# A change to a kernel

A Trainium2 kernel in raw Bass. Each change is traced through the code before it is run; then its result is given, and at the end why.

## The inputs

From the reference program:

~~~python
kernel_name = 'mk_seq_postln_d1_jaxref_r8_fe4c9a'
~~~

The reference program's inputs, by name, type and shape:

~~~text
L0_attn_X: float32 [32, 256, 128]
L0_attn_Wq: float32 [2, 8, 128, 16]
L0_attn_Wk: float32 [2, 8, 128, 16]
L0_attn_Wv: float32 [2, 8, 128, 16]
L0_attn_W_G: float32 [2, 128, 128]
L0_attn_W_O: float32 [2, 128, 128]
L0_attn_gn_w: float32 [2, 128]
L0_attn_gn_b: float32 [2, 128]
L0_attn_ln1_w: float32 [2, 128]
L0_attn_ln1_b: float32 [2, 128]
L0_attn_ln2_w: float32 [2, 128]
L0_attn_ln2_b: float32 [2, 128]
L0_attn_ffn_w1: float32 [2, 128, 512]
L0_attn_ffn_b1: float32 [2, 512]
L0_attn_ffn_w2: float32 [2, 512, 128]
L0_attn_ffn_b2: float32 [2, 128]
L0_ffn_ln_g: float32 [128]
L0_ffn_ln_b: float32 [128]
L0_ffn_wq: float32 [128, 128]
L0_ffn_wk: float32 [128, 128]
L0_ffn_wv: float32 [128, 128]
L0_ffn_wo: float32 [128, 128]
L0_ffn_gate_w: float32 [8, 128]
L0_ffn_w1: float32 [8, 128, 512]
L0_ffn_b1: float32 [8, 512]
L0_ffn_w2: float32 [8, 512, 128]
L0_ffn_b2: float32 [8, 128]
~~~

## The kernel

This version passes the check below. Parts that the changes do not touch are left out, as marked.

~~~python
from contextlib import ExitStack
import concourse.bass as bass
from concourse import mybir
F32 = mybir.dt.float32
BF16 = mybir.dt.bfloat16
ALU = mybir.AluOpType
ACT = mybir.ActivationFunctionType
AX = mybir.AxisListType
P = 128
D = 128
FFN = 512
NF = FFN // P
LAYERS = 2
SEQS, L = 32, 256
UNIT = 512
NC = UNIT // P
SPU = UNIT // L
UNITS = SEQS // SPU
TURNS = UNITS // 2
EPS = 1e-5
PARTS = 3
Q_PART = (0, 0, 0, 1, 1, 2)
K_PART = (0, 1, 2, 0, 1, 0)
TERMS = len(Q_PART)
RH, RE = 8, 16
RROWS = TERMS * RE
HEADS = SPU * RH
STACK_DMAS = 2 * TERMS
AH, AE = 32, 4
QUADS = 4
TILES = AH // QUADS
SLOT = 8
EXPERTS = 8
VW = 2 * AE
def flat(t):
    return t.rearrange("p a b -> p (a b)")
def layer_norm_stats(nc, dve, src, bn, mv, halves_done, halves_seen, done, count):
    for c in range(NC):
        last = nc.vector.bn_stats(bn[:, c], src[:, c])
    last.then_inc(halves_done, 1)
    dve.wait_ge(halves_done, count)
    dve.sem_inc(halves_seen, 1)
    for c in range(NC):
        last = nc.vector.bn_aggr(mv[:, c], bn[:, c])
    last.then_inc(done, 1)
def inverse_root(nc, pool, mv, var, rstd, eps, minus_half, stats_done, var_done, done, count):
    pool.wait_ge(stats_done, count)
    nc.gpsimd.tensor_tensor(var[:], mv[:, :, 1], eps[:], ALU.add).then_inc(var_done, 1)
    pool.wait_ge(var_done, count)
    nc.gpsimd.tensor_tensor(rstd[:], var[:], minus_half[:], ALU.pow).then_inc(done, 1)
def normalise(nc, dve, src, dst, mv, rstd, rstd_done, count, done):
    dve.wait_ge(rstd_done, count)
    for c in range(NC):
        last = nc.vector.tensor_scalar(dst[:, c], src[:, c], mv[:, c, 0:1], rstd[:, c:c + 1],
                                       ALU.subtract, ALU.mult)
    last.then_inc(done, 1)
def retention_block(nc, bank, x1_all, X, Wq, Wk, Wv, W_G, W_O, gn_w, gn_b, ln1_w, ln1_b, ln2_w, ln2_b,
                    ffn_w1, ffn_b1, ffn_w2, ffn_b2, c_xpos, c_mask, c_ident):
    x_units = X.rearrange("(n s) (h p) d -> p n (s h) d", s=SPU, p=P)
    LOAD, NORM_1, APPLY_1, TURN_1, SCALE_1, Q, K, V, G = 0, 2, 4, 5, 6, 7, 8, 9, 10
    GATE, STACK, HEAD_0 = 12, 10, 14
    EACH, MASK_AFTER, PV_AFTER = 2, 0, 1
    Y = HEAD_0 + HEADS // EACH + PV_AFTER
    GROUP = RH // 2
    GROUPS = HEADS // GROUP
    TURN_Y, MEAN, VARIANCE, DEVIATION, Z = Y + 1, Y + 2, Y + 3, Y + 4, Y + 5
    TURN_Z, ZT, O, RES, APPLY_2, TURN_2, SCALE_2, F1 = Y + 6, Y + 7, Y + 8, Y + 9, Y + 11, Y + 12, Y + 13, Y + 14
    F2 = F1 + NF + 1
    SUM = F2 + NC
    OUT, STEPS = SUM + 2, SUM + 1
    OUT = SUM
    LAG = STEPS // 2
    with ExitStack() as ctx:
        def sb(name, shape, dt=F32):
            return ctx.enter_context(nc.sbuf_tensor(name, shape, dt))
        def two(name, shape, dt=F32):
            return [sb(f"{name}{u}", shape, dt) for u in range(2)]
        used = []
        def sem(name):
            used.append(nc.alloc_semaphore(name))
            return used[-1]
        def sems(names):
            return [[sem(f"{n}_{u}") for u in range(2)] for n in names.split()]
        ident = sb("ident", [P, P])
# ... lines 85 to 87 left out
        eps = sb("eps", [P, NC])
# ... lines 89 to 97 left out
        gnw_s = sb("gnw_s", [P, LAYERS, D])
        gnb_s = sb("gnb_s", [P, LAYERS, D])
# ... lines 100 to 111 left out
        qk = two("qk", [P, 2, UNIT])
        part = two("part", [P, 2, PARTS, UNIT], BF16)
        q_stack = two("q_stack", [P, RH, UNIT], BF16)
        k_stack = two("k_stack", [P, RH, UNIT], BF16)
# ... lines 116 to 118 left out
        gate_w = two("gate_w", [P, NC, D])
        gate_b = two("gate_b", [P, NC, D])
        PB = 2 * GROUP
# ... lines 122 to 126 left out
        g_sum = two("g_sum", [P, NC * RH])
        g_stat = two("g_stat", [P, NC * RH])
        dev = two("dev", [P, NC, D])
        zT = two("zT", [P, UNIT])
        stacks_free = sem("stacks_free")
        loaded, turned_w, padded = sem("weights_loaded"), sem("weights_turned"), sem("v_pad_zeroed")
        x_in, x_summed, x1_ready, x1_stored = sems("x_in x_summed x1_ready x1_stored")
        n_half, n_seen, n_stat, n_var, n_root = sems("n_half n_seen n_stat n_var n_root")
# ... lines 135 to 138 left out
        rotated, full = sems("q_rotated k_rotated"), sems("q_full k_full")
        part_done = [sems(f"{q}_part0 {q}_part1 {q}_part2") for q in "qk"]
        part_left = sems("q_left k_left")
        stacked, = sems("stacked")
        v_ready, tanh_done, gate_done, gates_done = sems("v_ready tanh_done gate_done gates_done")
        s_mm, s_off, s_masked, pv_mm = sems("s_mm s_off s_masked pv_mm")
        y_done, y_turn = sems("y_done y_turn")
        g_sum_done, g_mean, g_dev, g_sq, g_sqsum, g_var, g_sd, g_root, g_norm, g_scaled, z_done = sems(
            "g_sum_done g_mean g_dev g_sq g_sqsum g_var g_sd g_root g_norm g_scaled z_done")
        z_turn, zT_done, o_mm, o_res, resb_done, f2_mm, f_res = sems(
            "z_turn zT_done o_mm o_res resb_done f2_mm f_res")
        f1_mm = sems("f1_mm0 f1_mm1 f1_mm2 f1_mm3")
        gelu_done = sems("gelu0 gelu1 gelu2 gelu3")
        def B(u, i):
            return bank[4 * u + i]
        def norm_count(it, l, second=0):
            return it * (2 * LAYERS + 1) + (2 * l + second + 1)
        def chunk(t, c):
            return t[:, c * P:(c + 1) * P]
        def wait(eng, s, n):
            if not isinstance(n, int) or n > 0:
                eng.wait_ge(s, n)
        def head_at(j):
            return 2 * (j % GROUP) + j // GROUP % 2
        def head(s, after=0):
            i = s - HEAD_0 - after
            return range(i * EACH, (i + 1) * EACH) if 0 <= i < HEADS // EACH else range(0)
        F_BANK = (2, 3, 0, 1)
        S_BANK = (3, 0)
# ... lines 168 to 182 left out
        def steps(step, it, last):
            for t in range(LAYERS * STEPS):
                for u in range(2):
                    at = t + (1 - u) * LAG
                    if at < LAYERS * STEPS:
                        step(u, it, at // STEPS, at % STEPS)
                    elif not last:
                        step(u, it + 1, at // STEPS - LAYERS, at % STEPS)
        def run(eng, step):
            for t in range(LAG):
                step(0, 0, 0, t)
            with eng.Fori(0, TURNS - 1) as it:
                steps(step, it, False)
            steps(step, TURNS - 1, True)
        @block.sync
        def _(sp):
            for dst, src in loads:
                with nc.allow_non_contiguous_dma("weights, once"):
                    sp.dma_start(dst, src).then_inc(loaded, 16)
            def load_x(u, it):
                p, turn = sp.snap(it * 2 + u), sp.snap(it * 1)
                wait(sp, x_summed[u], turn)
                sp.dma_start(xin[u][:].unsqueeze(1), x_units[:, bass.ds(p, 1)]).then_inc(x_in[u], 16)
            def step(u, it, l, s):
                n = sp.snap(it * LAYERS + (l + 1))
                if (l, s) == (0, LOAD):
                    load_x(u, it)
                if s == STACK:
                    wait(sp, pv_mm[u], (n - 1) * GROUPS)
                    sp.sem_inc(stacks_free, 1)
                    for i, (stack, parts) in enumerate(((q_stack, Q_PART), (k_stack, K_PART))):
                        for p in range(PARTS):
                            wait(sp, part_done[i][p][u], n)
                            for t in range(TERMS):
                                if parts[t] == p:
                                    sp.dma_start(stack[u][t * RE:(t + 1) * RE], part[u][:, i, p]
                                                 ).then_inc(stacked[u], 16)
                if (l, s) == (LAYERS - 1, OUT):
                    p, turn = sp.snap(it * 2 + u), sp.snap(it + 1)
                    wait(sp, x1_ready[u], turn)
                    sp.dma_start(x1_all[:, bass.ds(p, 1)], xh[u][:].unsqueeze(1)).then_inc(x1_stored[u], 16)
            run(sp, step)
            for u in range(2):
                sp.wait_ge(x1_stored[u], 16 * TURNS)
        @block.tensor
        def _(pe):
            pe.wait_ge(loaded, all_loaded)
            pe.wait_ge(turned_w, 1)
            def scores(u, n, j):
                s, h = j // RH, head_at(j)
                if j >= 2:
                    wait(pe, s_masked[u], (n - 1) * HEADS + (j - 1))
                b = B(u, S_BANK[j % 2])
                t0 = s * L
                nc.tensor.matmul(b[:, 0:L], k_stack[u][0:RROWS, h, t0:t0 + P],
                                 q_stack[u][0:RROWS, h, t0:t0 + L], start=True, stop=True)
                nc.tensor.matmul(b[:, L:L + P], k_stack[u][0:RROWS, h, t0 + P:t0 + L],
                                 q_stack[u][0:RROWS, h, t0 + P:t0 + L], start=True, stop=True
                                 ).then_inc(s_mm[u], 1)
            def times_v(u, n, g):
                s, odd = g // 2, g % 2
                wait(pe, s_masked[u], (n - 1) * HEADS + (g + 1) * GROUP)
                o = [B(u, 1)[32 * i:32 * (i + 1), s * L:(s + 1) * L] for i in range(GROUP)]
                p = [prob[u][(g * GROUP + i) % PB] for i in range(GROUP)]
                for i in range(GROUP):
                    nc.tensor.matmul(o[i], v_pad[u][:, 2 * s, 2 * i + odd], flat(p[i][:, 0:2]),
                                     start=(odd == 0), stop=False, skip_group_check=True)
                for i in range(GROUP):
                    t = nc.tensor.matmul(o[i][:, P:L], v_pad[u][:, 2 * s + 1, 2 * i + odd], p[i][:, 2],
                                         start=False, stop=(odd == 1), skip_group_check=True)
                t.then_inc(pv_mm[u], 1)
            def step(u, it, l, s):
                n = it * LAYERS + (l + 1)
# ... lines 256 to 274 left out
                                             start=True, stop=True)
                    t.then_inc(g_mm[u], 1)
                if s == HEAD_0:
                    wait(pe, stacked[u], n * (16 * STACK_DMAS))
                    wait(pe, rotated[1][u], n)
                    wait(pe, v_ready[u], n)
                for j in head(s):
# ... lines 282 to 291 left out
                if s == TURN_Z:
                    wait(pe, z_done[u], n)
                    for c in range(NC):
                        t = nc.tensor.transpose(chunk(B(u, 3), c), dev[u][:, c], ident[:])
# ... lines 296 to 323 left out
        def _(act):
            act.wait_ge(loaded, all_loaded)
            act.wait_ge(padded, 1)
            def step(u, it, l, s):
                n = it * LAYERS + (l + 1)
                if s == SCALE_1:
                    wait(act, n1_turn[u], n)
                    nc.scalar.activation(hT[u][:], B(u, 0)[:], ACT.Identity, scale=ln_s[:, 0, l:l + 1],
                                         bias=ln_s[:, 1, l:l + 1]).then_inc(n1_hT[u], 1)
                for i in range(2):
                    if s == (Q, K)[i] + 2:
                        if i == 0:
                            wait(act, stacked[u], (n - 1) * (16 * STACK_DMAS))
                        wait(act, full[i][u], n)
                        nc.scalar.activation(part[u][:, i, 0], qk[u][:, i], ACT.Copy
                                             ).then_inc(part_done[i][0][u], 1)
                if s == V + 2:
                    wait(act, v_mm[u], n)
                    v = B(u, 1)[:].rearrange("p (c r o e) -> p c r o e", c=NC, o=2, e=RE)
                    for odd in range(2):
                        a = nc.scalar.activation(v_pad[u][:, :, odd::2, odd * RE:(odd + 1) * RE], v[:, :, :, odd],
                                                 ACT.Copy)
                    a.then_inc(v_ready[u], 1)
                if s == G + 1:
                    wait(act, g_mm[u], n)
                    nc.scalar.activation(gate_t[u][:], B(u, 2)[:], ACT.Tanh, scale=0.5).then_inc(tanh_done[u], 1)
                for j in head(s):
                    wait(act, s_mm[u], (n - 1) * HEADS + (j + 1))
                    wait(act, pv_mm[u], (n - 1) * GROUPS + max(j // GROUP - PB // GROUP + 1, 0))
                    nc.scalar.activation(prob[u][j % PB][:, 1], B(u, S_BANK[j % 2])[:, P:L], ACT.Copy
                                         ).then_inc(s_off[u], 1)
                if s == Y:
                    wait(act, pv_mm[u], n * GROUPS)
                    nc.scalar.activation(y[u][:], B(u, 1)[:], ACT.Copy).then_inc(y_done[u], 1)
                if s == VARIANCE:
                    wait(act, g_dev[u], n)
                    nc.scalar.activation(gate_t[u][:], flat(dev[u]), ACT.Square).then_inc(g_sq[u], 1)
                if s == DEVIATION:
                    wait(act, g_var[u], n)
                    nc.scalar.activation(g_sum[u][:], g_stat[u][:], ACT.Sqrt).then_inc(g_sd[u], 1)
                if s == ZT:
                    wait(act, z_turn[u], n)
                    nc.scalar.activation(zT[u][:], B(u, 3)[:], ACT.Copy).then_inc(zT_done[u], 1)
                if s == SCALE_2:
                    wait(act, n2_turn[u], n)
                    nc.scalar.activation(hT[u][:], B(u, 1)[:], ACT.Identity, scale=ln_s[:, 2, l:l + 1],
                                         bias=ln_s[:, 3, l:l + 1]).then_inc(n2_hT[u], 1)
                for f in range(NF):
                    if s == F1 + f + (1 if f < NF - 1 else 0):
                        wait(act, f1_mm[f][u], n)
                        nc.scalar.activation(hidden[u][:, f], B(u, F_BANK[f])[:], ACT.Gelu,
                                             bias=b1_s[:, l, f:f + 1]).then_inc(gelu_done[f][u], 1)
            run(act, step)
        @block.gpsimd
        def _(pool):
            nc.gpsimd.memset(minus_half[:], -0.5)
            nc.gpsimd.memset(eps[:], EPS)
            for u in range(2):
                t = nc.gpsimd.memset(v_pad[u][:], 0.0)
            t.then_inc(padded, 1)
            pool.wait_ge(padded, 1)
            pool.wait_ge(loaded, all_loaded)
            def root(u, n):
                inverse_root(nc, pool, mv[u], var[u], rstd[u], eps, minus_half, n_stat[u], n_var[u], n_root[u], n)
            def step(u, it, l, s):
                n = it * LAYERS + (l + 1)
                if s == NORM_1 + 1:
                    root(u, norm_count(it, l))
                if s == GATE + 1:
                    wait(pool, gate_done[u], n)
                    nc.gpsimd.tensor_tensor(gate_w[u][:], gate[u][:],
                                            gnw_s[:, l].unsqueeze(1).to_broadcast([P, NC, D]), ALU.mult)
                    nc.gpsimd.tensor_tensor(gate_b[u][:], gate[u][:],
                                            gnb_s[:, l].unsqueeze(1).to_broadcast([P, NC, D]), ALU.mult
                                            ).then_inc(gates_done[u], 1)
                if s == RES + 1:
                    root(u, norm_count(it, l, 1))
                    nc.gpsimd.tensor_tensor(resb[u][:], res[u][:],
                                            b2_s[:, l].unsqueeze(1).to_broadcast([P, NC, D]), ALU.add
                                            ).then_inc(resb_done[u], 1)
                if (l, s) == (LAYERS - 1, SUM):
                    root(u, norm_count(it, LAYERS))
            run(pool, step)
        @block.vector
        def _(dve):
# ... lines 409 to 412 left out
                    nc.vector.tensor_copy(wqk[:, l, 2 * i], src)
                    nc.vector.tensor_scalar(wqk[:, l, 2 * i + 1, 0::2], src[:, 1::2], -1.0, None, ALU.mult)
                    t = nc.vector.tensor_copy(wqk[:, l, 2 * i + 1, 1::2], src[:, 0::2])
            t.then_inc(turned_w, 1)
            def by_seq(t):
                return t.rearrange("p (s t) -> p s t", s=SPU)
            def by_head(t):
                return t.rearrange("p (g e) -> p g e", e=RE)
            def per_head(t):
                return t[:].unsqueeze(2).to_broadcast([P, NC * RH, RE])
            def stats(u, src, n):
                layer_norm_stats(nc, dve, src[u], bn[u], mv[u], n_half[u], n_seen[u], n_stat[u], n)
            def rotate(u, n, i):
                cos = xpos[:, 2 * i].unsqueeze(1).to_broadcast([P, SPU, L])
                sin = xpos[:, 2 * i + 1].unsqueeze(1).to_broadcast([P, SPU, L])
                if i == 1:
                    wait(dve, full[0][u], n)
                wait(dve, mm_of[i][0][u], n)
                nc.vector.tensor_tensor(by_seq(rot_a[u][:]), by_seq(B(u, (1, 3)[i])[:]), cos, ALU.mult)
                wait(dve, mm_of[i][1][u], n)
                nc.vector.tensor_tensor(by_seq(rot_b[u][:]), by_seq(B(u, (2, 0)[i])[:]), sin, ALU.mult
                                        ).then_inc(rotated[i][u], 1)
                wait(dve, rotated[i][u], n)
                nc.vector.tensor_tensor(qk[u][:, i], rot_a[u][:], rot_b[u][:], ALU.add).then_inc(full[i][u], 1)
            def split(u, n, i):
                wait(dve, part_done[i][0][u], n)
                nc.vector.tensor_tensor(qk[u][:, i], qk[u][:, i], part[u][:, i, 0], ALU.subtract
                                        ).then_inc(part_left[i][u], 1)
                wait(dve, part_left[i][u], n)
                nc.vector.tensor_copy(part[u][:, i, 1], qk[u][:, i]).then_inc(part_done[i][1][u], 1)
                wait(dve, part_done[i][1][u], n)
                nc.vector.tensor_tensor(part[u][:, i, 2], qk[u][:, i], part[u][:, i, 1], ALU.subtract
                                        ).then_inc(part_done[i][2][u], 1)
            def step(u, it, l, s):
                n = it * LAYERS + (l + 1)
                src = xin if l == 0 else res
# ... lines 449 to 458 left out
                for i in range(2):
                    if s == (Q, K)[i] + 1:
                        rotate(u, n, i)
                    if s == (Q, K)[i] + 2:
                        split(u, n, i)
                if s == GATE:
                    wait(dve, tanh_done[u], n)
                    nc.vector.scalar_tensor_tensor(flat(gate[u]), gate_t[u][:], 1.0, B(u, 2)[:], ALU.add, ALU.mult
# ... lines 467 to 473 left out
                if s == MEAN:
                    wait(dve, y_turn[u], n)
                    nc.vector.tensor_reduce(g_sum[u][:], by_head(B(u, 2)[:]), AX.X, ALU.add
                                            ).then_inc(g_sum_done[u], 1)
                    wait(dve, g_sum_done[u], n)
                    nc.vector.tensor_scalar(g_stat[u][:], g_sum[u][:], 1.0 / RE, None, ALU.mult
                                            ).then_inc(g_mean[u], 1)
                    wait(dve, g_mean[u], n)
                    nc.vector.tensor_tensor(by_head(flat(dev[u])), by_head(B(u, 2)[:]), per_head(g_stat[u]),
                                            ALU.subtract).then_inc(g_dev[u], 1)
                if s == DEVIATION:
                    wait(dve, g_sq[u], n)
                    nc.vector.tensor_reduce(g_sum[u][:], by_head(gate_t[u][:]), AX.X, ALU.add
                                            ).then_inc(g_sqsum[u], 1)
                    wait(dve, g_sqsum[u], n)
                    nc.vector.tensor_scalar(g_stat[u][:], g_sum[u][:], 1.0 / RE, EPS, ALU.mult, ALU.add
                                            ).then_inc(g_var[u], 1)
                if s == Z:
                    wait(dve, g_sd[u], n)
                    nc.vector.reciprocal(g_stat[u][:], g_sum[u][:]).then_inc(g_root[u], 1)
                    wait(dve, g_root[u], n)
                    nc.vector.tensor_tensor(by_head(y[u][:]), by_head(flat(dev[u])), per_head(g_stat[u]), ALU.mult
                                            ).then_inc(g_norm[u], 1)
                    wait(dve, g_norm[u], n)
                    wait(dve, gates_done[u], n)
                    nc.vector.scalar_tensor_tensor(y[u][:], y[u][:], 0.5, flat(gate_w[u]), ALU.mult, ALU.mult
                                                   ).then_inc(g_scaled[u], 1)
                    wait(dve, g_scaled[u], n)
                    nc.vector.scalar_tensor_tensor(flat(dev[u]), flat(gate_b[u]), 0.5, y[u][:], ALU.mult, ALU.add
                                                   ).then_inc(z_done[u], 1)
                if s == RES:
                    wait(dve, o_mm[u], n)
                    nc.vector.tensor_tensor(flat(res[u]), B(u, 0)[:], flat(src[u]), ALU.add).then_inc(o_res[u], 1)
                    wait(dve, o_res[u], n)
                    stats(u, res, norm_count(it, l, 1))
                if s == APPLY_2:
                    normalise(nc, dve, res[u], xh[u], mv[u], rstd[u], n_root[u], norm_count(it, l, 1), n2_done[u])
                if s == F2 + NC - 1:
                    wait(dve, f2_mm[u], n)
                    wait(dve, resb_done[u], n)
                    nc.vector.tensor_tensor(flat(res[u]), B(u, 2)[:], flat(resb[u]), ALU.add).then_inc(f_res[u], 1)
                if (l, s) == (LAYERS - 1, SUM):
                    wait(dve, f_res[u], (it + 1) * LAYERS)
                    nc.vector.tensor_tensor(resb[u][:], res[u][:], xin[u][:], ALU.add).then_inc(x_summed[u], 1)
                    wait(dve, x_summed[u], it + 1)
                    stats(u, resb, norm_count(it, LAYERS))
# ... lines 520 to 523 left out
def attention_block(nc, bank, x1_all, terms, out, ln_g, ln_b, wq, wk, wv, wo, w1, b1, w2, b2, c_ident):
    out_units = out.rearrange("(n s) (h p) d -> p n (s h) d", s=SPU, p=P)
    SLOTS = 2 * SPU * TILES
    FIRST, LEAD = 11, 11
    FILLS = 4
    PAIR_TILES = SPU * TILES
    QROWS = AE * TERMS * QUADS
    LN_AT, TURN_AT, Q_AT, K_AT, V_AT = (1, 14), (3, 16), (4, 17), (5, 18), (6, 22)
    Q_TERMS_AT, K_TERMS_AT, READ_AT = (5, 18), (6, 19), (6, 22)
    ATTEND_AT, O_AT, OT_AT, F1_AT, F2_AT, OUT_AT = (10, 24), (11, 25), (12, 26), (13, 27), (14, 28), (15, 29)
    MAX_AT = {3: 2, 11: 3, 19: 4, 27: 5}
    COLLECT_AT = {0: 0, 7: 1, 15: 2, 22: 3}
    SPREAD_WRITES, SPREAD_READS = 6, 2 * QUADS
    with ExitStack() as ctx:
        def sb(name, shape, dt=F32):
            return ctx.enter_context(nc.sbuf_tensor(name, shape, dt))
        def two(name, shape, dt=F32):
            return [sb(f"{name}{u}", shape, dt) for u in range(2)]
        sem = nc.alloc_semaphore
        ident = sb("a_ident", [P, P])
        ident_bf = sb("a_ident_bf", [P, P], BF16)
        minus_half, eps = sb("a_minus_half", [P, NC]), sb("a_eps", [P, NC])
# ... lines 546 to 558 left out
        part = sb("a_part", [P, 2, PARTS, UNIT], BF16)
# ... lines 560 to 581 left out
        part_done = [[sem(f"a{q}_part{i}") for i in range(PARTS)] for q in "qk"]
        part_left = [sem("aq_left"), sem("ak_left")]
        terms_out, stacked = sem("terms_out"), sem("a_stacked")
        v_mm, v_ready = sem("av_mm"), sem("av_ready")
        a_mm, a_max, b_mm, b_exp, pv_mm, pv_out, pv_moved = map(sem, (
            "a_mm", "a_max", "b_mm", "b_exp", "apv_mm", "pv_out", "pv_moved"))
# ... lines 588 to 595 left out
        W_DMAS = 4
        def wait(eng, s, n):
            if not isinstance(n, int) or n > 0:
                eng.wait_ge(s, n)
        def chunk(t, c):
            return t[:, c * P:(c + 1) * P]
        def where(T):
            return (T // PAIR_TILES) % 2, (T // TILES) % SPU, T % TILES
        def b_bank(n):
            return (n - FIRST * FILLS) % 3
        A_BANK = bank[0:2]
        B_BANK = bank[2:5]
        PV_BANK, PREP, TAIL = bank[5], bank[6], bank[7]
# ... lines 609 to 618 left out
        def _(sp):
# ... lines 620 to 622 left out
            def load_x_ln(p):
                p, n = sp.snap(p), sp.snap(p * 1)
                wait(sp, xh_done, n)
                sp.dma_start(x_ln[:].unsqueeze(1), x1_all[:, bass.ds(p, 1)]).then_inc(x_ln_in, 16)
            def load_x_res(p):
                p, n = sp.snap(p), sp.snap(p * 1)
                wait(sp, o_done, n)
                sp.sem_inc(sp_seen, 1)
                wait(sp, x_b2_done, n)
                sp.dma_start(x_res[:].unsqueeze(1), x1_all[:, bass.ds(p, 1)]).then_inc(x_res_in, 16)
# ... lines 633 to 647 left out
            def write_terms(p, i):
                if i == 0:
                    wait(sp, stacked, p * (16 * SPREAD_READS))
                    sp.sem_inc(sp_seen, 1)
                part_of, seen = (Q_PART, K_PART)[i], -1
                for c0, c1 in ((0, 3), (3, 5), (5, 6)):
                    for q in range(seen + 1, part_of[c1 - 1] + 1):
                        wait(sp, part_done[i][q], p + 1)
                        sp.sem_inc(sp_seen, 1)
                        seen = q
# ... lines 658 to 663 left out
            def read_terms(p, u):
                wait(sp, b_mm, (p - 1) * (PAIR_TILES * FILLS))
                sp.sem_inc(sp_seen, 1)
                wait(sp, terms_out, (p + 1) * (16 * SPREAD_WRITES))
                r = QROWS // QUADS
                for j in range(QUADS):
                    for i, dst in ((1, k_dense[u][r * j:r * (j + 1)]), (0, q_bd[u][r * j:r * (j + 1), j])):
                        sp.dma_start(dst, terms[i, :, 32 * j:32 * (j + 1)]).then_inc(stacked, 16)
            def spread_max(h, u, s):
                wait(sp, mT_done, h + 1)
                sp.sem_inc(sp_seen, 1)
                for j in range(QUADS):
                    sp.dma_start(q_bd[u][QROWS + PARTS * j:QROWS + PARTS * (j + 1), j, :, s * L:(s + 1) * L],
                                 mT[j * PARTS * TILES:(j + 1) * PARTS * TILES]).then_inc(m_in, 16)
            def store(p):
                p, n = sp.snap(p), sp.snap(p + 1)
                wait(sp, y_ready, n)
                sp.dma_start(out_units[:, bass.ds(p, 1)], y_s[:].unsqueeze(1)).then_inc(stored, 16)
# ... lines 682 to 727 left out
        def _(pe):
# ... lines 729 to 731 left out
            def prep_turn(p):
                wait(pe, xh_done, p + 1)
                wait(pe, v_ready, p)
                for c in range(NC):
                    t = nc.tensor.transpose(chunk(PREP, c), xh[:, c], ident[:])
                t.then_inc(x_turn, 1)
            def prep_qk(p, i):
                wait(pe, hT_done, p + 1)
                if i == 1:
                    wait(pe, part_left[0], p + 1)
                nc.tensor.matmul(PREP[:], wqk_p[:, i].rearrange("p j d t -> p (j d t)"), hT[:], start=True, stop=True
                                 ).then_inc(qk_mm[i], 1)
            def prep_v(p):
                wait(pe, part_left[1], p + 1)
                for c in range(NC):
                    t = nc.tensor.matmul(chunk(PREP, c), chunk(hT, c), wv_s[:], start=True, stop=True)
                t.then_inc(v_mm, 1)
            def turn_max(h):
                wait(pe, m_part2, h + 1)
                wait(pe, mT_done, h)
                for q in range(2):
                    t = nc.tensor.matmul(chunk(PREP, q), m_part[:, q], ident_bf[:], start=True, stop=True)
                t.then_inc(m_turn, 1)
            def a_fill(it, a, f):
                u, s, t = where(a)
                n = (it * SLOTS + a) * FILLS + f
                if f == 0 and t == 0 and s == 0:
                    wait(pe, stacked, (it * 2 + (a // PAIR_TILES + 1)) * (16 * SPREAD_READS))
                wait(pe, a_max, n - 1)
                for i in range(2):
                    j = 2 * (f % 2) + i
                    q0 = s * L + (f // 2) * P
                    m = nc.tensor.matmul(A_BANK[f % 2][:, i * L:(i + 1) * L], q_bd[u][0:QROWS, j, t, q0:q0 + P],
                                         k_dense[u][0:QROWS, t, s * L:(s + 1) * L], start=True, stop=True)
                m.then_inc(a_mm, 1)
            def b_fill(it, T, f):
                u, s, t = where(T)
                n = T * FILLS + f
                if f == 0 and t == 0:
                    wait(pe, m_in, (it * 4 + (T // TILES + 1)) * (16 * QUADS))
                first = FIRST * FILLS
                prev = first if first <= n < first + 3 else n - 2
                wait(pe, b_exp, it * (SLOTS * FILLS) + prev)
                j, k0 = 2 * (f % 2), s * L + (f // 2) * P
                nc.tensor.matmul(B_BANK[b_bank(n)][:], k_dense[u][:, t, k0:k0 + P],
                                 q_bd[u][:, j:j + 2, t, s * L:(s + 1) * L], start=True, stop=True).then_inc(b_mm, 1)
            def times_v(it, T):
# ... lines 779 to 785 left out
                for k in range(2):
                    for j in range(QUADS):
                        m = nc.tensor.matmul(PV_BANK[32 * j:32 * j + VW, (T % 2) * L:(T % 2 + 1) * L],
                                             v_ones[u][:, 2 * s + k, QUADS * t + j], prob[T % 2][:, k, j],
                                             start=(k == 0), stop=(k == 1), skip_group_check=True)
                m.then_inc(pv_mm, 1)
            def project(p):
                wait(pe, att_done, p * 2 + 2)
                wait(pe, y_sum, p)
                for c in range(NC):
                    t = nc.tensor.matmul(chunk(TAIL, c), chunk(att, c), wo_p[:], start=True, stop=True)
                t.then_inc(o_mm, 1)
            def turn_o(p):
                wait(pe, o_done, p + 1)
                for c in range(NC):
                    t = nc.tensor.transpose(chunk(TAIL, c), o_s[:, c], ident[:])
                t.then_inc(o_turn, 1)
            def expert_in(p, u, f, halves):
                if f == 0:
                    wait(pe, w_in, (p + 1) * (16 * W_DMAS))
                    wait(pe, mT_done, halves)
                wait(pe, oT_done, p + 1)
                if f >= 2:
                    wait(pe, gelu, p * NF + (f - 1))
                nc.tensor.matmul((PREP, TAIL)[f % 2][:], w1_s[u][:, f * P:(f + 1) * P], oT[:], start=True, stop=True
                                 ).then_inc(f1_mm, 1)
            def expert_out(p, u):
                wait(pe, gelu, (p + 1) * NF)
                for c in range(NC):
                    for f in range(NF):
                        t = nc.tensor.matmul(chunk(TAIL, c), chunk(hidden[:, f], c), w2_s[u][:, f],
                                             start=(f == 0), stop=(f == NF - 1))
                t.then_inc(f2_mm, 1)
            def slots(it, last):
                for k in range(SLOTS):
                    T, a = FIRST + k, FIRST + LEAD + k
                    for f in range(FILLS):
                        if f == 0 and k in MAX_AT and not (last and MAX_AT[k] > 3):
                            if k in (11, 27) and not last:
                                wait(pe, v_ready, it * 2 + (3 if k == 11 else 4))
                            if k == 19:
                                wait(pe, part_left[1], it * 2 + 4)
                            turn_max(it * 4 + MAX_AT[k])
                        for u in range(2):
# ... lines 830 to 876 left out
        def _(act):
# ... lines 878 to 880 left out
            def scale_hT(p):
                wait(act, x_turn, p + 1)
                nc.scalar.activation(hT[:], PREP[:], ACT.Identity, scale=g_s[:, 0:1], bias=g_s[:, 1:2]
                                     ).then_inc(hT_done, 1)
            def first_part(p, i):
                if i == 0:
                    wait(act, terms_out, p * (16 * SPREAD_WRITES))
                wait(act, qk_mm[i], p + 1)
                nc.scalar.activation(part[:, i, 0], PREP[:], ACT.Copy).then_inc(part_done[i][0], 1)
            def second_part(p, i):
                wait(act, part_left[i], p + 1)
                nc.scalar.activation(part[:, i, 1], left[:], ACT.Copy).then_inc(part_done[i][1], 1)
            def keep_v(p, u):
                wait(act, v_mm, p + 1)
                wait(act, pv_mm, (p - 1) * PAIR_TILES)
                nc.scalar.activation(v_ones[u][:, :, :, 0:AE], PREP[:].rearrange("p (c h d) -> p c h d", c=NC, d=AE),
                                     ACT.Copy).then_inc(v_ready, 1)
            def keep_max(h):
                wait(act, m_in, h * (16 * QUADS))
                wait(act, m_turn, h + 1)
                nc.scalar.activation(mT[:], PREP[:, 0:L], ACT.Copy).then_inc(mT_done, 1)
            def exp(it, T, f):
                n = T * FILLS + f
                wait(act, b_mm, it * (SLOTS * FILLS) + (n + 1))
                if f == 0:
                    wait(act, pv_mm, it * SLOTS + (T - 1))
                j = 2 * (f % 2)
                nc.scalar.activation(prob[T % 2][:, f // 2, j:j + 2].rearrange("p j q -> p (j q)"), B_BANK[b_bank(n)][:],
                                     ACT.Exp, scale=AE ** -0.5).then_inc(b_exp, 1)
            def keep_pv(it, T):
                t = T % TILES
                if t == 1:
                    wait(act, pv_moved, (it * 4 + (T // TILES - 1)) * (16 * 2 * QUADS))
                wait(act, pv_mm, it * SLOTS + (T + 1))
                nc.scalar.activation(pv_s[T // TILES % 2][:, t - 1:t + 1].rearrange("p t q -> p (t q)"), PV_BANK[:], ACT.Copy
                                     ).then_inc(pv_out, 1)
            def keep_oT(p):
                wait(act, o_turn, p + 1)
                wait(act, f1_mm, p * NF)
                nc.scalar.activation(oT[:], TAIL[:], ACT.Copy).then_inc(oT_done, 1)
            def gelus(p, u):
                wait(act, f2_mm, p)
                for f in range(NF):
                    wait(act, f1_mm, p * NF + (f + 1))
                    nc.scalar.activation(hidden[:, f], (PREP, TAIL)[f % 2][:], ACT.Gelu, bias=b1_s[u][:, f:f + 1]
                                         ).then_inc(gelu, 1)
            def slots(it, last):
                for k in range(SLOTS):
                    T = FIRST + k
# ... lines 930 to 983 left out
            def norm_root(p):
                inverse_root(nc, pool, mv, var, rstd, eps, minus_half, n_stat, n_var, n_root, p + 1)
            def third_part(p, i):
                wait(pool, part_done[i][1], p + 1)
                nc.gpsimd.tensor_tensor(part[:, i, 2], left[:], part[:, i, 1], ALU.subtract
                                        ).then_inc(part_done[i][2], 1)
            def split_max(h, par):
                def parts(c):
                    return m_part[:, :, 0:PARTS * QUADS * TILES].rearrange(
                        "p q (j c t) -> p q j c t", j=QUADS, c=PARTS)[:, :, :, c]
# ... lines 994 to 1005 left out
            def collect(h, s):
                wait(pool, att_done, h)
                pool.sem_inc(pool_seen, 1)
                wait(pool, pv_out, (h + 1) * (TILES // 2))
                pool.sem_inc(pool_seen, 1)
                for j in range(QUADS):
                    for k, dst in enumerate((att_n, att_d)):
                        pool.dma_start(dst[32 * j:32 * (j + 1), s * L:(s + 1) * L],
                                     pv_s[s][32 * j + AE * k:32 * j + AE * (k + 1)]).then_inc(pv_moved, 16)
            def add_b2(p, u):
                wait(pool, x_res_in, (p + 1) * 16)
                wait(pool, w_in, (p + 1) * (16 * W_DMAS))
                wait(pool, y_sum, p)
                nc.gpsimd.tensor_tensor(x_b2[:], x_res[:], b2_s[u][:].unsqueeze(1).to_broadcast([P, NC, D]), ALU.add
                                        ).then_inc(x_b2_done, 1)
            def out_root(p):
                inverse_root(nc, pool, mv2, var2, rstd2, eps, minus_half, n2_stat, n2_var, n2_root, p + 1)
# ... lines 1023 to 1063 left out
            def norm_stats(p):
                wait(dve, x_ln_in, (p + 1) * 16)
                layer_norm_stats(nc, dve, x_ln, bn, mv, n_half, n_seen, n_stat, p + 1)
            def norm_apply(p):
                wait(dve, x_turn, p)
                normalise(nc, dve, x_ln, xh, mv, rstd, n_root, p + 1, xh_done)
            def take_first_part(p, i):
                if i == 0:
                    wait(dve, part_done[1][2], p)
                else:
                    wait(dve, part_done[0][2], p + 1)
                wait(dve, part_done[i][0], p + 1)
                nc.vector.tensor_tensor(left[:], PREP[:], part[:, i, 0], ALU.subtract).then_inc(part_left[i], 1)
            def maxima(it, a, f):
                u, s, t = where(a)
                n = (it * SLOTS + a) * FILLS + f
                if t == 0 and f == 0:
                    wait(dve, m_left_done, it * 4 + (a // TILES - 1))
                wait(dve, a_mm, n + 1)
                q, j = f // 2, 2 * (f % 2)
                nc.vector.tensor_reduce(mx[s][:, q, t, j:j + 2], A_BANK[f % 2][:].rearrange("p (j k) -> p j k", j=2),
                                        AX.X, ALU.max).then_inc(a_max, 1)
            def attend_half(it, g):
                s, h, p = g % 2, it * 4 + g, it * 2 + g // 2
                c = slice(s * L, (s + 1) * L)
                wait(dve, pv_moved, (h + 1) * (16 * 2 * QUADS))
                nc.vector.reciprocal(att_d[:, c], att_d[:, c]).then_inc(sums_inv, 1)
                wait(dve, sums_inv, h + 1)
                wait(dve, o_mm, p)
                nc.vector.tensor_tensor(att[:, c], att_n[:, c], att_d[:, c], ALU.mult).then_inc(att_done, 1)
            def add_residual(p):
                wait(dve, o_mm, p + 1)
                wait(dve, x_res_in, (p + 1) * 16)
                wait(dve, o_turn, p)
                nc.vector.tensor_tensor(flat(o_s), TAIL[:], flat(x_res), ALU.add).then_inc(o_done, 1)
            def add_expert(p):
                wait(dve, f2_mm, p + 1)
                wait(dve, x_b2_done, p + 1)
                wait(dve, stored, p * 16)
                nc.vector.tensor_tensor(flat(y_s), TAIL[:], flat(x_b2), ALU.add).then_inc(y_sum, 1)
            def out_stats(p):
                wait(dve, y_sum, p + 1)
                layer_norm_stats(nc, dve, y_s, bn2, mv2, n2_half, n2_seen, n2_stat, p + 1)
            def finish(p):
                normalise(nc, dve, y_s, y_s, mv2, rstd2, n2_root, p + 1, y_ready)
# ... lines 1109 to 1148 left out
def build(nc, out, attn_in, ffn_in, c_xpos, c_mask, c_ident):
    with ExitStack() as ctx:
        bank = [ctx.enter_context(nc.psum_tensor(f"bank{i}", [P, 512], F32)) for i in range(8)]
        x1_all = ctx.enter_context(nc.sbuf_tensor("x1_all", [P, UNITS, NC, D], F32))
        used = retention_block(nc, bank, x1_all, *attn_in, c_xpos, c_mask, c_ident)
        nc.clear_and_free_semaphores(used)
        nc.all_engine_barrier()
        terms = nc.dram_tensor("terms", [2, TERMS, P, UNIT], BF16, kind="Internal").ap()
        attention_block(nc, bank, x1_all, terms, out, *ffn_in, c_ident)
# ... lines 1158 to 1161 left out
    scale = base[None, :] ** (pos / np.float32(512.0)).astype(np.float64)[:, None]
# ... lines 1163 to 1176 left out
_A = ["X", "Wq", "Wk", "Wv", "W_G", "W_O", "gn_w", "gn_b", "ln1_w", "ln1_b", "ln2_w", "ln2_b",
      "ffn_w1", "ffn_b1", "ffn_w2", "ffn_b2"]
_F = ["ln_g", "ln_b", "wq", "wk", "wv", "wo", "w1", "b1", "w2", "b2"]
def kernel(**inputs):
# ... lines 1181 to 1188 left out
    for k, v in arrays.items():
        args[k] = nc.dram_tensor(k, v.shape, mybir.dt.from_np(v.dtype), kind="ExternalInput").ap()
    out = nc.dram_tensor("out_0_dram", (SEQS, L, D), F32, kind="ExternalOutput").ap()
# ... lines 1192 to 1196 left out
~~~

## The check

Each version is built for the chip and then run in the instruction-level simulator with its race detector on. The run must end, and the outputs must be finite and agree with the reference within bounds. A version can fail by a data race, a semaphore race, a deadlock, NaN or inf, wrong values, a read of memory that it has not written, or a refusal by the build. The simulator fills memory that was never written with NaN and refuses most reads of bytes that still belong to an earlier tile.

## Change 1, to the kernel above

~~~diff
--- before.py
+++ after.py
@@ -25,7 +25,6 @@
 RH, RE = 8, 16
 RROWS = TERMS * RE
 HEADS = SPU * RH
-STACK_DMAS = 2 * TERMS
 AH, AE = 32, 4
 QUADS = 4
 TILES = AH // QUADS
@@ -58,7 +57,7 @@
                     ffn_w1, ffn_b1, ffn_w2, ffn_b2, c_xpos, c_mask, c_ident):
     x_units = X.rearrange("(n s) (h p) d -> p n (s h) d", s=SPU, p=P)
     LOAD, NORM_1, APPLY_1, TURN_1, SCALE_1, Q, K, V, G = 0, 2, 4, 5, 6, 7, 8, 9, 10
-    GATE, STACK, HEAD_0 = 12, 10, 14
+    GATE, STACK, K_STACK, HEAD_0 = 12, 10, 12, 14
     EACH, MASK_AFTER, PV_AFTER = 2, 0, 1
     Y = HEAD_0 + HEADS // EACH + PV_AFTER
     GROUP = RH // 2
@@ -128,7 +127,7 @@
         g_stat = two("g_stat", [P, NC * RH])
         dev = two("dev", [P, NC, D])
         zT = two("zT", [P, UNIT])
-        stacks_free = sem("stacks_free")
+        stack_free = [sem("q_stack_free"), sem("k_stack_free")]
         loaded, turned_w, padded = sem("weights_loaded"), sem("weights_turned"), sem("v_pad_zeroed")
         x_in, x_summed, x1_ready, x1_stored = sems("x_in x_summed x1_ready x1_stored")
         n_half, n_seen, n_stat, n_var, n_root = sems("n_half n_seen n_stat n_var n_root")
@@ -139,12 +138,12 @@
         rotated, full = sems("q_rotated k_rotated"), sems("q_full k_full")
         part_done = [sems(f"{q}_part0 {q}_part1 {q}_part2") for q in "qk"]
         part_left = sems("q_left k_left")
-        stacked, = sems("stacked")
+        stacked = sems("q_stacked k_stacked")
         v_ready, tanh_done, gate_done, gates_done = sems("v_ready tanh_done gate_done gates_done")
         s_mm, s_off, s_masked, pv_mm = sems("s_mm s_off s_masked pv_mm")
         y_done, y_turn = sems("y_done y_turn")
-        g_sum_done, g_mean, g_dev, g_sq, g_sqsum, g_var, g_sd, g_root, g_norm, g_scaled, z_done = sems(
-            "g_sum_done g_mean g_dev g_sq g_sqsum g_var g_sd g_root g_norm g_scaled z_done")
+        g_sum_done, g_dev, g_gated, g_sq, g_sqsum, g_sd, g_root, g_norm, z_done = sems(
+            "g_sum_done g_dev g_gated g_sq g_sqsum g_sd g_root g_norm z_done")
         z_turn, zT_done, o_mm, o_res, resb_done, f2_mm, f_res = sems(
             "z_turn zT_done o_mm o_res resb_done f2_mm f_res")
         f1_mm = sems("f1_mm0 f1_mm1 f1_mm2 f1_mm3")
@@ -194,6 +193,16 @@
             with eng.Fori(0, TURNS - 1) as it:
                 steps(step, it, False)
             steps(step, TURNS - 1, True)
+        def stack_parts(eng, u, n, i):
+            wait(eng, pv_mm[u], (n - 1) * GROUPS)
+            eng.sem_inc(stack_free[i], 1)
+            for p in range(PARTS):
+                wait(eng, part_done[i][p][u], n)
+                eng.sem_inc(stack_free[i], 1)
+                for t in range(TERMS):
+                    if (Q_PART, K_PART)[i][t] == p:
+                        eng.dma_start((q_stack, k_stack)[i][u][t * RE:(t + 1) * RE], part[u][:, i, p]
+                                      ).then_inc(stacked[i][u], 16)
         @block.sync
         def _(sp):
             for dst, src in loads:
@@ -208,15 +217,7 @@
                 if (l, s) == (0, LOAD):
                     load_x(u, it)
                 if s == STACK:
-                    wait(sp, pv_mm[u], (n - 1) * GROUPS)
-                    sp.sem_inc(stacks_free, 1)
-                    for i, (stack, parts) in enumerate(((q_stack, Q_PART), (k_stack, K_PART))):
-                        for p in range(PARTS):
-                            wait(sp, part_done[i][p][u], n)
-                            for t in range(TERMS):
-                                if parts[t] == p:
-                                    sp.dma_start(stack[u][t * RE:(t + 1) * RE], part[u][:, i, p]
-                                                 ).then_inc(stacked[u], 16)
+                    stack_parts(sp, u, n, 0)
                 if (l, s) == (LAYERS - 1, OUT):
                     p, turn = sp.snap(it * 2 + u), sp.snap(it + 1)
                     wait(sp, x1_ready[u], turn)
@@ -275,7 +276,8 @@
                                              start=True, stop=True)
                     t.then_inc(g_mm[u], 1)
                 if s == HEAD_0:
-                    wait(pe, stacked[u], n * (16 * STACK_DMAS))
+                    for i in range(2):
+                        wait(pe, stacked[i][u], n * (16 * TERMS))
                     wait(pe, rotated[1][u], n)
                     wait(pe, v_ready[u], n)
                 for j in head(s):
@@ -332,11 +334,14 @@
                                          bias=ln_s[:, 1, l:l + 1]).then_inc(n1_hT[u], 1)
                 for i in range(2):
                     if s == (Q, K)[i] + 2:
-                        if i == 0:
-                            wait(act, stacked[u], (n - 1) * (16 * STACK_DMAS))
+                        wait(act, stacked[i][u], (n - 1) * (16 * TERMS))
                         wait(act, full[i][u], n)
                         nc.scalar.activation(part[u][:, i, 0], qk[u][:, i], ACT.Copy
                                              ).then_inc(part_done[i][0][u], 1)
+                    if s == (Q, K)[i] + 3:
+                        wait(act, part_left[i][u], n)
+                        nc.scalar.activation(part[u][:, i, 1], qk[u][:, i], ACT.Copy
+                                             ).then_inc(part_done[i][1][u], 1)
                 if s == V + 2:
                     wait(act, v_mm[u], n)
                     v = B(u, 1)[:].rearrange("p (c r o e) -> p c r o e", c=NC, o=2, e=RE)
@@ -359,8 +364,9 @@
                     wait(act, g_dev[u], n)
                     nc.scalar.activation(gate_t[u][:], flat(dev[u]), ACT.Square).then_inc(g_sq[u], 1)
                 if s == DEVIATION:
-                    wait(act, g_var[u], n)
-                    nc.scalar.activation(g_sum[u][:], g_stat[u][:], ACT.Sqrt).then_inc(g_sd[u], 1)
+                    wait(act, g_sqsum[u], n)
+                    nc.scalar.activation(g_stat[u][:], g_sum[u][:], ACT.Sqrt, scale=1.0 / RE, bias=eps[:, 0:1]
+                                         ).then_inc(g_sd[u], 1)
                 if s == ZT:
                     wait(act, z_turn[u], n)
                     nc.scalar.activation(zT[u][:], B(u, 3)[:], ACT.Copy).then_inc(zT_done[u], 1)
@@ -383,12 +389,20 @@
             t.then_inc(padded, 1)
             pool.wait_ge(padded, 1)
             pool.wait_ge(loaded, all_loaded)
+            pool.wait_ge(turned_w, 1)
             def root(u, n):
                 inverse_root(nc, pool, mv[u], var[u], rstd[u], eps, minus_half, n_stat[u], n_var[u], n_root[u], n)
             def step(u, it, l, s):
                 n = it * LAYERS + (l + 1)
                 if s == NORM_1 + 1:
                     root(u, norm_count(it, l))
+                for i in range(2):
+                    if s == (Q, K)[i] + 4:
+                        wait(pool, part_done[i][1][u], n)
+                        nc.gpsimd.tensor_tensor(part[u][:, i, 2], qk[u][:, i], part[u][:, i, 1], ALU.subtract
+                                                ).then_inc(part_done[i][2][u], 1)
+                if s == K_STACK:
+                    stack_parts(pool, u, n, 1)
                 if s == GATE + 1:
                     wait(pool, gate_done[u], n)
                     nc.gpsimd.tensor_tensor(gate_w[u][:], gate[u][:],
@@ -396,6 +410,9 @@
                     nc.gpsimd.tensor_tensor(gate_b[u][:], gate[u][:],
                                             gnb_s[:, l].unsqueeze(1).to_broadcast([P, NC, D]), ALU.mult
                                             ).then_inc(gates_done[u], 1)
+                if s == VARIANCE:
+                    wait(pool, g_dev[u], n)
+                    nc.gpsimd.tensor_tensor(y[u][:], flat(dev[u]), flat(gate_w[u]), ALU.mult).then_inc(g_gated[u], 1)
                 if s == RES + 1:
                     root(u, norm_count(it, l, 1))
                     nc.gpsimd.tensor_tensor(resb[u][:], res[u][:],
@@ -413,6 +430,8 @@
                     nc.vector.tensor_copy(wqk[:, l, 2 * i], src)
                     nc.vector.tensor_scalar(wqk[:, l, 2 * i + 1, 0::2], src[:, 1::2], -1.0, None, ALU.mult)
                     t = nc.vector.tensor_copy(wqk[:, l, 2 * i + 1, 1::2], src[:, 0::2])
+            nc.vector.tensor_scalar(gnw_s[:], gnw_s[:], -0.5, None, ALU.mult)
+            t = nc.vector.tensor_scalar(gnb_s[:], gnb_s[:], 0.5, None, ALU.mult)
             t.then_inc(turned_w, 1)
             def by_seq(t):
                 return t.rearrange("p (s t) -> p s t", s=SPU)
@@ -434,15 +453,10 @@
                                         ).then_inc(rotated[i][u], 1)
                 wait(dve, rotated[i][u], n)
                 nc.vector.tensor_tensor(qk[u][:, i], rot_a[u][:], rot_b[u][:], ALU.add).then_inc(full[i][u], 1)
-            def split(u, n, i):
+            def leave(u, n, i):
                 wait(dve, part_done[i][0][u], n)
                 nc.vector.tensor_tensor(qk[u][:, i], qk[u][:, i], part[u][:, i, 0], ALU.subtract
                                         ).then_inc(part_left[i][u], 1)
-                wait(dve, part_left[i][u], n)
-                nc.vector.tensor_copy(part[u][:, i, 1], qk[u][:, i]).then_inc(part_done[i][1][u], 1)
-                wait(dve, part_done[i][1][u], n)
-                nc.vector.tensor_tensor(part[u][:, i, 2], qk[u][:, i], part[u][:, i, 1], ALU.subtract
-                                        ).then_inc(part_done[i][2][u], 1)
             def step(u, it, l, s):
                 n = it * LAYERS + (l + 1)
                 src = xin if l == 0 else res
@@ -460,7 +474,7 @@
                     if s == (Q, K)[i] + 1:
                         rotate(u, n, i)
                     if s == (Q, K)[i] + 2:
-                        split(u, n, i)
+                        leave(u, n, i)
                 if s == GATE:
                     wait(dve, tanh_done[u], n)
                     nc.vector.scalar_tensor_tensor(flat(gate[u]), gate_t[u][:], 1.0, B(u, 2)[:], ALU.add, ALU.mult
@@ -476,31 +490,22 @@
                     nc.vector.tensor_reduce(g_sum[u][:], by_head(B(u, 2)[:]), AX.X, ALU.add
                                             ).then_inc(g_sum_done[u], 1)
                     wait(dve, g_sum_done[u], n)
-                    nc.vector.tensor_scalar(g_stat[u][:], g_sum[u][:], 1.0 / RE, None, ALU.mult
-                                            ).then_inc(g_mean[u], 1)
-                    wait(dve, g_mean[u], n)
-                    nc.vector.tensor_tensor(by_head(flat(dev[u])), by_head(B(u, 2)[:]), per_head(g_stat[u]),
-                                            ALU.subtract).then_inc(g_dev[u], 1)
+                    nc.vector.scalar_tensor_tensor(by_head(flat(dev[u])), per_head(g_sum[u]), 1.0 / RE,
+                                                   by_head(B(u, 2)[:]), ALU.mult, ALU.subtract
+                                                   ).then_inc(g_dev[u], 1)
                 if s == DEVIATION:
                     wait(dve, g_sq[u], n)
                     nc.vector.tensor_reduce(g_sum[u][:], by_head(gate_t[u][:]), AX.X, ALU.add
                                             ).then_inc(g_sqsum[u], 1)
-                    wait(dve, g_sqsum[u], n)
-                    nc.vector.tensor_scalar(g_stat[u][:], g_sum[u][:], 1.0 / RE, EPS, ALU.mult, ALU.add
-                                            ).then_inc(g_var[u], 1)
                 if s == Z:
                     wait(dve, g_sd[u], n)
-                    nc.vector.reciprocal(g_stat[u][:], g_sum[u][:]).then_inc(g_root[u], 1)
+                    nc.vector.reciprocal(g_stat[u][:], g_stat[u][:]).then_inc(g_root[u], 1)
                     wait(dve, g_root[u], n)
-                    nc.vector.tensor_tensor(by_head(y[u][:]), by_head(flat(dev[u])), per_head(g_stat[u]), ALU.mult
+                    wait(dve, g_gated[u], n)
+                    nc.vector.tensor_tensor(by_head(flat(dev[u])), by_head(y[u][:]), per_head(g_stat[u]), ALU.mult
                                             ).then_inc(g_norm[u], 1)
                     wait(dve, g_norm[u], n)
-                    wait(dve, gates_done[u], n)
-                    nc.vector.scalar_tensor_tensor(y[u][:], y[u][:], 0.5, flat(gate_w[u]), ALU.mult, ALU.mult
-                                                   ).then_inc(g_scaled[u], 1)
-                    wait(dve, g_scaled[u], n)
-                    nc.vector.scalar_tensor_tensor(flat(dev[u]), flat(gate_b[u]), 0.5, y[u][:], ALU.mult, ALU.add
-                                                   ).then_inc(z_done[u], 1)
+                    nc.vector.tensor_tensor(flat(dev[u]), flat(dev[u]), flat(gate_b[u]), ALU.add).then_inc(z_done[u], 1)
                 if s == RES:
                     wait(dve, o_mm[u], n)
                     nc.vector.tensor_tensor(flat(res[u]), B(u, 0)[:], flat(src[u]), ALU.add).then_inc(o_res[u], 1)
~~~

### Trace

**Step 1. The diff, hunk by hunk.**
- Constants: `STACK_DMAS` goes; `K_STACK = 12` comes.
- Semaphores: `stacks_free` becomes `stack_free[0..1]`; `stacked` becomes a q and a k pair. `g_mean`, `g_var`, `g_scaled` go; `g_gated` comes.
- `stack_parts` is new: sync moves the q parts at step 10, gpsimd the k parts at step 12.
- PE at `HEAD_0` waits for both `stacked` lists at `n * (16 * TERMS)`.
- ACT waits `stacked[i]` per half and makes part 1. Its Sqrt now reads `g_sum` with a scale and `eps` as bias, and writes `g_stat`.
- Pool waits `turned_w`, makes part 2, issues the k DMAs, and at `VARIANCE` writes `y = dev * gate_w`.
- DVE scales `gnw_s` and `gnb_s` in place. `split` shrinks to `leave`. The group norm is rewritten, and the `gates_done` wait goes.

**Step 2. Numbers.** `HEADS` = 16, so Y = 14 + 8 + 1 = 23, MEAN 25, VARIANCE 26, DEVIATION 27, Z 28, RES 32. F1 = 37, F2 = 42, SUM = 46, STEPS = 47, LAG = 23. The prologue runs unit 0 through steps 0 to 22; afterwards unit 0 runs 23 steps ahead of unit 1, and unit 0 is emitted first in each pair.

**Step 3. Stack counts.** Each half has TERMS = 6 DMAs of 16, so 96 per layer. `Q_PART` holds 3, 2 and 1 terms for parts 0, 1 and 2, as does `K_PART`. The PE waits 96n on each list. Can layer n+1 fill layer n's count? Its DMAs follow `wait(eng, pv_mm[u], (n - 1) * GROUPS)`, which lies behind the PE wait. The full 96 is always required, so partial DMA completions cannot pass it. Closed.

**Step 4. The three parts across engines.** Q: step 9 is ACT part 0 and DVE `leave`; step 10 is ACT part 1 after `part_left`; step 11 is Pool part 2 after `part_done[i][1]`. K is one step later, and its Pool part 2 is emitted at step 12 before `stack_parts`. May ACT or Pool overwrite a part that a DMA still reads? ACT waits `stacked[i][u], (n - 1) * (16 * TERMS)` before part 0, and parts 1 and 2 follow it through semaphores. May the next `rotate` overwrite `qk` while Pool reads it? Its projection is behind the previous layer's scores, which wait for `stacked`, which waits for part 2. Closed on the printed waits and on layer order.

**Step 5. Deadlock.** Pool at step 12 waits for ACT's part 1 of step 11, for DVE's `leave` of step 10 and for its own part 2 just issued. Pool at 26 waits for DVE at 25. Emission is by step with the same unit order on all engines, and each dependency points back. For n = 1 the `pv_mm` wait is zero and skipped. No cycle shows in the printed lines.

**Step 6. Setup scaling.** `gnw_s` is scaled by -0.5 and `gnb_s` by 0.5 on DVE, after the DMA loads if the omitted opening lines wait for `loaded`. `turned_w` moves to the last instruction, and `pool.wait_ge(turned_w, 1)` precedes every Pool read. Closed apart from that omitted wait.

**Step 7. Signs.** `dev` is now sum/16 - y, the negative deviation; `gate_w` carries -0.5, so the product is positive half. The Square is unaffected. sqrt(sum/16 + eps), then reciprocal, matches the earlier formula. The values agree.

**Step 8. Operands.** The new `scalar_tensor_tensor` has one PSUM input, `B(u, 2)`, and `g_sum` in SBUF; the PSUM page allows one. Pool's new operations use only SBUF. The Sqrt bias `eps[:, 0:1]` is a [P, 1] operand. Who wrote it? The Pool memset precedes the `v_pad` memsets, whose last one raises `padded`, and ACT waits for `padded`. Each core takes its shares in order, so that increment covers `eps`.

**Step 9. `g_sum`, `g_stat`, `dev`, `y`.** ACT writes `g_stat` after `g_sqsum`, and DVE's earlier read of it was followed by the `g_norm` wait. Pool's write of `y` after `g_dev` follows DVE's `y_turn` wait, so the PE has finished reading `y`. DVE overwrites `dev` at Z after `g_sd` (ACT's Square is done) and `g_gated` (Pool's read is done). The in-place add waits for `g_norm`. All closed.

**Step 10. `gate_w` and `gate_b`.** The removed `wait(dve, gates_done[u], n)` covered both. DVE's read of `gate_b` now follows `g_gated`, raised by a later Pool instruction; per-core order covers that one.

`gate_w` is now read on Pool itself:
`wait(pool, g_dev[u], n)` then `tensor_tensor(y[u][:], flat(dev[u]), flat(gate_w[u]), ALU.mult)`.
The writer is Pool's step 13, which raises `gates_done` with `gate_b`. Does any printed wait between them imply that write's completion? `g_dev` comes from DVE at 25, behind `g_sum_done`, `y_turn`, `y_done`, `pv_mm`; that chain comes from the scores, V and the masks and holds no Pool instruction after step 13. `K_STACK` at 12 comes before the gate products. No printed line waits for `gates_done` any more.

**Step 11. Could the other unit close it?** First trip, unit 0: 13 is in the prologue; at 26 unit 1 is at 3, but unit 0 is emitted first, so unit 1's root comes afterwards. Unit 1 has run only steps 0 to 2, with no Pool work. Unit 1, layer 0: 13 to 26 meets unit 0 at 36 to 46 and then 0 to 2 of layer 1; the SUM root belongs only to the last layer. So a Pool wait on a later Pool instruction does not intervene. In a later trip, unit 0's layer 0 does meet unit 1's SUM root, which waits `n_var`; that closes only some trips.

**Step 12. Does program order suffice?** The GPSIMD page of the Trainium skill says completion does not hold back the next Pool instruction; its stated stale read concerns partitions written by a different core. Here reader and writer use the same partitions, so per-core order would probably give right values on silicon. Yet the kernel waits on its own semaphore for a same-engine read after write: `var_done` in `inverse_root`, `padded` before `eps`. A detector that orders by semaphores finds nothing between `gate_w`'s write and this read. How it treats a same-core Pool pair is not shown, so the finding is probable, not certain.

**Step 13. Remaining places.** Semaphores: 9 removed, 8 added. `stack_free[i]` has one incrementing engine each and no waiter. No new buffer.

**Step 14. Forecast.** Counts, signs and cross-engine orders hold. The one unguarded access is Pool's `gate_w` read at VARIANCE, left bare on the first trip for both units. The forecast is a data race there; a pass remains possible if Pool program order counts.

Verdict before the run: it fails with a data race (chance of passing: 40 in 100).

### Result

The version failed with a data race.

~~~text
RaceCondition: Single-core race (core 0)
READ(gate_w0) without proper synchronization with prior op WRITE(gate_w0) which is Pool instruction #20, but this READ is only synchronized with Pool instructions through #13.
Prior Instruction I-2459 :  PL TensorTensor wait:S[gate_done_0]>=1 out=[dt.float32@gate_w0_set:[[512, 128], [1, 512]]] in=[dt.float32@gate0_set:[[512, 128], [1, 512]], dt.float32@gnw_s_set:[[256, 128], [0, 4], [1, 128]]] op=AluOpType.mult 
Current Instruction I-2471 :  PL TensorTensor wait:S[g_dev_0]>=R[Pool_tmp_2468] out=[dt.float32@y0_set:[[512, 128], [1, 512]]] in=[dt.float32@dev0_set:[[512, 128], [1, 512]], dt.float32@gate_w0_set:[[512, 128], [1, 512]]] op=AluOpType.mult  update:S[g_gated_0]++1
~~~

## Trying a fix

Step 10 names this fault: I-2471 at `VARIANCE` reads `gate_w0`, written by I-2459, Pool #20, while its waits cover Pool only through #13. Pool needs its own `gates_done` wait before that read; `gate_b` then stays ordered through `g_gated`.

~~~diff
--- before.py
+++ after.py
@@ -412,4 +412,5 @@
                                             ).then_inc(gates_done[u], 1)
                 if s == VARIANCE:
+                    wait(pool, gates_done[u], n)
                     wait(pool, g_dev[u], n)
                     nc.gpsimd.tensor_tensor(y[u][:], flat(dev[u]), flat(gate_w[u]), ALU.mult).then_inc(g_gated[u], 1)
~~~

`gates_done` rises with the `gate_b` product, issued after the `gate_w` product on Pool, so count n covers both, as `padded` covers `eps`. The increment for n is emitted 13 steps earlier on Pool, and the one for n + 1 follows the wait, so neither a deadlock nor a semaphore race arises. The remaining risk is a second fault in the moved parts, the Pool DMAs or the rewritten norm; their printed orders hold. Chance of passing: 87 in 100.

The patched version passed the check.

The run confirms that Pool's `wait(pool, gates_done[u], n)` closes the race and that no deadlock or semaphore race follows; the patched version was not run on a chip. It cures the fault and gives up no part of the change. Pool waits there for its own earlier product. A DVE wait on `gates_done` before the instruction that raises `g_dev` would be another place; it was not tried.

## Why change 1 failed

An earlier Pool compute instruction counts as complete for a later one only where a wait reaches a semaphore raised by it or by a Pool compute instruction after it, or where an explicit drain stands between; queue order alone does not count. The message shows that queue order alone does not count; the patched run shows that the `gate_b` product's increment also covers the `gate_w` product, which raises no semaphore. Before the change, DVE's wait on `gates_done` stood before its reads of both products. The added Pool wait is a real ordering wait.

On a chip, the GPSIMD page places the stale-read hazard where a different core wrote the partitions, and says a core starts the next instruction after finishing its share. Here both operands cover 128 partitions from the same start, so each core reads what it wrote. Likely only the checker objects; not run.

The trace in hindsight. The forecast was right, by the true cause. Steps 10 and 11 decided it, and they hold.

One step is too wide. Step 5 says "the `pv_mm` wait is zero and skipped". That holds on Pool for unit 0 in the prologue, where `n` is an integer. Unit 1's first layer runs inside `Fori`, so its wait is issued with value 0 and met at once. The same step's "each dependency points back" is too wide as well: sync at `STACK` (10) waits for q's part 2, which Pool makes at step 11. Such a forward wait does not by itself deadlock: the patched version keeps it, and its run ended. No conclusion changes.

The result settles step 12's doubt: Pool program order does not satisfy the detector. Steps 6 and 9 rested partly on left-out lines, the opening `loaded` wait and the PE's `y_turn`.

To carry over. When a read moves onto the engine that wrote the buffer and the old consumer's wait is deleted, check that some wait, directly or through other engines, reaches a completion semaphore raised by the writer or by a later compute instruction on its engine, or that an explicit drain stands between. In this checker Pool queue order does not replace it, even where each core reads only its own partitions.
